# A change to a kernel

A Trainium2 kernel in raw Bass. Each change is traced through the code before it is run; then its result is given, and at the end why.

## The inputs

From the reference program:

~~~python
kernel_name = 'mk_seq_postln_d1_jaxref_r8_65ff3b'
~~~

The reference program's inputs, by name, type and shape:

~~~text
L0_attn_hidden_states: float32 [2, 1024, 128]
L0_attn_Wq: float32 [128, 128]
L0_attn_bq: float32 [128]
L0_attn_Wk: float32 [128, 128]
L0_attn_bk: float32 [128]
L0_attn_Wv: float32 [128, 128]
L0_attn_bv: float32 [128]
L0_ffn_ln1_g: float32 [128]
L0_ffn_ln1_b: float32 [128]
L0_ffn_ln2_g: float32 [128]
L0_ffn_ln2_b: float32 [128]
L0_ffn_wq: float32 [128, 128]
L0_ffn_bq: float32 [128]
L0_ffn_wk: float32 [128, 128]
L0_ffn_bk: float32 [128]
L0_ffn_wv: float32 [128, 128]
L0_ffn_bv: float32 [128]
L0_ffn_wo: float32 [128, 128]
L0_ffn_bo: float32 [128]
L0_ffn_gate_w: float32 [128, 8]
L0_ffn_gate_b: float32 [8]
L0_ffn_w1: float32 [8, 128, 512]
L0_ffn_b1: float32 [8, 512]
L0_ffn_w2: float32 [8, 512, 128]
L0_ffn_b2: float32 [8, 128]
~~~

## The kernel

This version passes the check below. Parts that the changes do not touch are left out, as marked.

~~~python
from contextlib import ExitStack
import numpy as np
import concourse.bass as bass
from concourse import mybir
ALU = mybir.AluOpType
ACT = mybir.ActivationFunctionType
AX_X = mybir.AxisListType.X
F32 = mybir.dt.float32
BF16 = mybir.dt.bfloat16
P = 128
B, SEQ, HS = 2, 1024, 128
H, D = 16, 8
BLK = 64
TT = SEQ // P
G = B * TT
E, F = 8, 512
FC = F // P
PAIRS = H // 2
UNITS = B * PAIRS
UB = 4
SLOT = 64
MROW = 6 * D
SCALE = float(np.float32(1.0 / np.sqrt(D)))
EPS = 1e-5
Q_HI, Q_MID, Q_LO = (0, 3, 1), (3, 2, 1), (5, 1, 1)
K_HI, K_HI2, K_MID, K_LO = (0, 2, 3), (5, 1, 1), (1, 2, 3), (2, 1, 1)
def block_col(i):
    return BLK * {0: 0, SEQ // BLK - 1: 1, 1: SEQ // BLK - 1}.get(i, i)
def mm(bank, rows, col, left, right):
    return dict(bank=bank, rows=rows, col=col, left=left, right=right)
ALL, LOW, UPP = (0, P), (0, BLK), (BLK, P)
class Layer:
    pass
def full_layer():
    L = Layer()
# ... lines 36 to 55 left out
def block_layer():
    L = Layer()
# ... lines 58 to 156 left out
    S, acts = L.slots, []
# ... lines 158 to 166 left out
    shared, before = {}, None
# ... lines 168 to 180 left out
def build(nc, x, Wq, bq, Wk, bk, Wv, bv, ln1_g, ln1_b, ln2_g, ln2_b, fwq, fbq, fwk, fbk, fwv, fbv, fwo, fbo,
          gate_w, gate_b, w1, b1, w2, b2, out):
    LAYERS = [mark_ends(block_layer()), mark_ends(full_layer())]
    PLANS = [plan(L) for L in LAYERS]
    with ExitStack() as ctx:
        def sb(name, shape, dt=F32):
            return ctx.enter_context(nc.sbuf_tensor(name, shape, dt))
        def pb(name, shape, dt=F32):
            return ctx.enter_context(nc.psum_tensor(name, shape, dt))
        def sem(name):
            return ctx.enter_context(nc.semaphore(name))
        X = sb("X", [P, G, HS])
        X1 = sb("X1", [P, G, HS])
        CTX = sb("CTX", [P, TT, B, H * D])
        XT = sb("XT", [P, G * P])
        QKV = sb("QKV", [P, G, 2 * HS])
        VST = sb("VST", [P, TT, B, H * D])
        QK = sb("QK", [P, 2, TT, B, H, SLOT], BF16)
        WQKV = sb("WQKV", [P, 3 * HS])
        WF = sb("WF", [P, 3 * HS])
        BIAS = sb("BIAS", [P, 2, 3 * HS])
        WO = sb("WO", [P, HS])
        GW = sb("GW", [P, E])
        ROWS = sb("ROWS", [P, 5, HS])
        GB = sb("GB", [P, E])
        B1R = sb("B1R", [E * FC, P])
        B1T = sb("B1T", [P, E * FC])
        B2 = sb("B2", [E, HS])
        IDF = sb("IDF", [P, P])
        IDB = sb("IDB", [P, P], BF16)
        QT = [sb(f"QT{i}", [P, SEQ], BF16) for i in range(UB)]
        KT = [sb(f"KT{i}", [P, 2, SEQ], BF16) for i in range(UB)]
        VB = [sb(f"VB{i}", [P, 3, TT, 2, 32]) for i in range(2)]
        PR = sb("PR", [P, 13, 512])
        NM = [sb(f"NM{i}", [P, 2 * TT]) for i in range(2)]
        NR = [sb(f"NR{i}", [P, 2 * TT]) for i in range(2)]
        MS = [sb(f"MS{i}", [P, 2, 3, TT], BF16) for i in range(2)]
        MT = [sb(f"MT{i}", [6 * TT, P], BF16) for i in range(2)]
        OS = sb("OS", [P, 512])
        WRAW = OS[:, 0:3 * HS].rearrange("p (i c) -> p i c", i=3)
        RS = sb("RS", [P, 2 * TT])
        ST = sb("ST", [P, G, 6])
        MV = sb("MV", [P, G, 2])
        VE = sb("VE", [P, G])
        SD = sb("SD", [P, G])
        RD = sb("RD", [P, G])
        LG = sb("LG", [P, G, E])
        LE = sb("LE", [P, G, E])
        LM = sb("LM", [P, G])
        OH = sb("OH", [P, G, E])
        OHT = VST[0:E].rearrange("p t b c -> p (t b c)")
        RANK = sb("RANK", [P, E])
        W1 = [sb(f"W1_{i}", [P, F]) for i in range(2)]
        W2 = [sb(f"W2_{i}", [P, FC, HS]) for i in range(2)]
        MID = [PR[:, 4 * i:4 * i + 4, :] for i in range(2)]
        MOE = CTX[:].rearrange("p t b c -> p (t b) c")
        HN2 = QKV[:].rearrange("p g c -> p (g c)")[:, 0:G * HS].rearrange("p (g c) -> p g c", g=G)
        PM = [pb(f"PM{i}", [P, 1024]) for i in range(2)]
        PE = [pb(f"PE{i}", [P, 512]) for i in range(2)]
        PO = pb("PO", [P, 512])
        PX = pb("PX", [P, 512])
        PXB = PX[:].bitcast(BF16)
        PMR = [PM[i // 2][:, 512 * (i % 2):512 * (i % 2) + 512] for i in range(4)]
        s_x = sem("s_x"); s_w = sem("s_w"); s_small = sem("s_small"); s_out = sem("s_out")
        s_ident = sem("s_ident"); s_init = sem("s_init"); s_const = sem("s_const"); s_rank = sem("s_rank")
        s_wt = sem("s_wt"); s_wready = sem("s_wready"); s_bscaled = sem("s_bscaled")
        s_src = sem("s_src")
        s_xt = sem("s_xt"); s_xte = sem("s_xte")
        s_proj = sem("s_proj"); s_proje = sem("s_proje")
        s_hi = sem("s_hi"); s_rem = sem("s_rem"); s_mid = sem("s_mid"); s_lo = sem("s_lo")
        s_trans = sem("s_trans"); s_qk = sem("s_qk")
# ... lines 252 to 254 left out
        s_av = sem("s_av"); s_oe = sem("s_oe"); s_ot = sem("s_ot"); s_rs = sem("s_rs"); s_ctx = sem("s_ctx")
        s_dve = sem("s_dve")
        s_var = sem("s_var"); s_std = sem("s_std")
        s_wo = sem("s_wo"); s_gate = sem("s_gate"); s_oh = sem("s_oh"); s_oht = sem("s_oht")
        s_ohte = sem("s_ohte"); s_b2m = sem("s_b2m"); s_b2e = sem("s_b2e")
        s_hid = sem("s_hid"); s_mida = sem("s_mida"); s_midv = sem("s_midv"); s_y = sem("s_y"); s_ye = sem("s_ye")
        s_we = [sem(f"s_we{i}") for i in range(2)]
        s_fin = sem("s_fin")
        NCONST = UB + 3 * TT + E
        NX = [len(L.exp_tiles) for L in LAYERS]
        NMX = [len(L.max_steps) for L in LAYERS]
        NAV = [len(L.av_groups) for L in LAYERS]
        BX = [0, UNITS * NX[0]]
        BM = [0, UNITS * NMX[0]]
        BA = [0, UNITS * NAV[0]]
        BU = [0, UNITS]
# ... lines 271 to 273 left out
        def run(eng, li, do):
            (head, body, tail), rounds, _ = PLANS[li]
            for kind, u, k in head:
                do(kind, u, u, k)
            with eng.Fori(0, rounds) as r:
                for kind, u, k in body:
                    do(kind, u, r * UB + u, k)
            for kind, u, k in tail:
                do(kind, u + 0, u, k)
        def unit_cols(t, u, n):
            return t[:, bass.ds(u * n, n)]
        block = ctx.enter_context(nc.Block())
        @block.sync
        def _(sp):
# ... lines 288 to 296 left out
            for i, v in enumerate((bq, bk, bv, fbq, fbk, fbv)):
                sp.dma_start(BIAS[:, i // 3, (i % 3) * HS:(i % 3 + 1) * HS], v.partition_broadcast(P)).then_inc(s_w, 16)
            for i, w in enumerate((fwq, fwk, fwv)):
                sp.dma_start(WF[:, i * HS:(i + 1) * HS], w[:, :]).then_inc(s_small, 16)
            sp.dma_start(WO[:], fwo[:, :]).then_inc(s_small, 16)
            sp.dma_start(GW[:], gate_w[:, :]).then_inc(s_small, 16)
            sp.dma_start(GB[:], gate_b.partition_broadcast(P)).then_inc(s_small, 16)
            for i, v in enumerate((ln1_g, ln1_b, ln2_g, ln2_b, fbo)):
                sp.dma_start(ROWS[:, i, :], v.partition_broadcast(P)).then_inc(s_small, 16)
            sp.dma_start(B1R[:], b1.rearrange("e (c f) -> (e c) f", f=P)).then_inc(s_small, 16)
            sp.dma_start(B2[:], b2[:, :]).then_inc(s_small, 16)
            for e in range(2):
                sp.dma_start(W1[e][:], w1[e]).then_inc(s_we[e], 16)
                sp.dma_start(W2[e][:], w2[e].rearrange("(c f) n -> f c n", f=P)).then_inc(s_we[e], 16)
            for li in range(2):
                def do(kind, u0, u, k, li=li):
                    if kind == "MT":
                        sp.wait_ge(s_mte, BU[li] + u + 1)
                        for h in range(2):
                            for part in range(3):
                                r = (h * 3 + part) * TT
                                row = h * SLOT + MROW + part
                                sp.dma_start(QT[u0 % UB][row:row + 1, :].rearrange("o (t q) -> o t q", t=TT),
                                             MT[u0 % 2][r:r + TT, :]).then_inc(s_mrow, 16)
                run(sp, li, do)
            with sp.Fori(0, E // 2 - 1) as r:
                for i in range(2):
                    e = r * 2 + (i + 2)
                    sp.wait_ge(s_y, r * (2 * 4) + (4 * (i + 1) + 2))
                    sp.dma_start(W1[i][:], w1[bass.ds(e, 1)].rearrange("o h f -> (o h) f")).then_inc(s_we[i], 16)
                    sp.dma_start(W2[i][:], w2[bass.ds(e, 1)].rearrange("o (c f) n -> (o f) c n", f=P)).then_inc(s_we[i], 16)
            for b in range(B):
                g = b * TT
                sp.wait_ge(s_fin, (b + 1) * TT)
                ob = out[b]
                sp.dma_start(ob[P:7 * P, :].rearrange("(j p) c -> p j c", p=P), X1[:, g + 1:g + 7, :]).then_inc(s_out, 16)
                for t, half, blk in ((0, 0, 0), (0, 1, 15), (7, 0, 14), (7, 1, 1)):
                    sp.dma_start(ob[blk * BLK:(blk + 1) * BLK, :],
                                 X1[half * BLK:(half + 1) * BLK, g + t, :]).then_inc(s_out, 16)
            sp.wait_ge(s_out, 16 * 5 * B)
        @block.gpsimd
        def _(pool):
            nc.gpsimd.memset(IDF[:], 0.0).then_inc(s_rank, 1)
            nc.gpsimd.memset(IDB[:], 0.0).then_inc(s_rank, 1)
            pool.wait_ge(s_rank, 2)
            for t in (IDF, IDB):
                nc.gpsimd.affine_select(out=t[:], in_=t[:], compare_op=ALU.not_equal, fill=1.0, base=0,
                                        pattern=[[-1, P]], channel_multiplier=1).then_inc(s_ident, 1)
            pool.wait_ge(s_ident, 2)
            n = 0
            for i in range(2):
                for kind, rows in enumerate((ALL, ALL, LOW, UPP)):
                    if kind == 0:
                        nc.gpsimd.memset(VB[i][:], 0.0).then_inc(s_init, 1)
                    else:
                        nc.gpsimd.memset(VB[i][rows[0]:rows[1], kind - 1, :, :, D:D + 1], 1.0).then_inc(s_init, 1)
                    n += 1
                    pool.wait_ge(s_init, n)
            for li, L in enumerate(LAYERS):
                def do(kind, u0, u, k, li=li, L=L):
# ... lines 357 to 369 left out
                    if kind == "MT":
# ... lines 371 to 377 left out
                        nc.gpsimd.tensor_copy(m[:, :, 0, :], a3).then_inc(s_split, 1)
                        pool.wait_ge(s_split, c + 1)
                        nc.gpsimd.tensor_tensor(r3, a3, m[:, :, 0, :], ALU.subtract).then_inc(s_split, 1)
                        pool.wait_ge(s_split, c + 2)
                        pool.nop(nofuse=True)
                        nc.gpsimd.tensor_copy(m[:, :, 1, :], r3).then_inc(s_split, 1)
                        pool.wait_ge(s_split, c + 3)
                        nc.gpsimd.tensor_tensor(m[:, :, 2, :], r3, m[:, :, 1, :], ALU.subtract).then_inc(s_split, 1)
                run(pool, li, do)
        @block.scalar
        def _(act):
            act.wait_ge(s_wt, 3)
            nc.scalar.mul(WQKV[:, 0:HS], PX[:, 0:HS], SCALE).then_inc(s_wready, 1)
            nc.scalar.copy(WQKV[:, HS:3 * HS], PX[:, HS:3 * HS]).then_inc(s_wready, 1)
            act.wait_ge(s_w, 16 * 9)
            for i in range(2):
                nc.scalar.mul(BIAS[:, i, 0:HS], BIAS[:, i, 0:HS], SCALE).then_inc(s_bscaled, 1)
            def project(li):
                for q in range(G // 4):
                    act.wait_ge(s_xt, 4 * li + q + 1)
                    nc.scalar.copy(XT[:, q * 512:(q + 1) * 512], PE[q % 2][:]).then_inc(s_xte, 1)
                for q in range(G // 4):
                    b, t0 = divmod(4 * q, TT)
                    act.wait_ge(s_proje, 2 * (G * li + 4 * q + 4))
                    src = [QKV[:, 4 * q:4 * q + 4, w * HS:(w + 1) * HS] for w in range(2)]
                    for w, (s0, n, st) in ((0, Q_HI), (1, K_HI), (1, K_HI2)):
                        for t in range(4):
                            o = QK[:, w, t0 + t, b, :, :]
                            o = o[:, :, 0:MROW].rearrange("p h (s d) -> p h s d", d=D)[:, :, s0:s0 + (n - 1) * st + 1:st, :]
                            i = src[w][:, t, :].rearrange("p (h d) -> p h d", d=D).unsqueeze(2).broadcast_to([P, H, n, D])
                            nc.scalar.copy(o, i).then_inc(s_hi, 1)
                    act.wait_ge(s_rem, 8 * (4 * li + q + 1))
                    for w, (s0, n, st) in ((0, Q_MID), (1, K_MID)):
                        for t in range(4):
                            o = QK[:, w, t0 + t, b, :, :]
                            o = o[:, :, 0:MROW].rearrange("p h (s d) -> p h s d", d=D)[:, :, s0:s0 + (n - 1) * st + 1:st, :]
                            i = src[w][:, t, :].rearrange("p (h d) -> p h d", d=D).unsqueeze(2).broadcast_to([P, H, n, D])
                            nc.scalar.copy(o, i).then_inc(s_mid, 1)
            for li, L in enumerate(LAYERS):
                if li == 1:
                    for n in range(2):
                        act.wait_ge(s_var, n + 1)
                        nc.scalar.activation(SD[:], VE[:], ACT.Sqrt).then_inc(s_std, 1)
                    act.wait_ge(s_small, 16 * 13)
                    nc.scalar.mul(WF[:, 0:HS], WF[:, 0:HS], SCALE).then_inc(s_wready, 1)
                project(li)
                def do(kind, u0, u, k, li=li, L=L):
                    if kind == "K":
                        wait(act, s_sc, BX[li] + (u - UB + 1) * NX[li] if not isinstance(u, int) or u >= UB
                             else BX[li])
                        act.wait_ge(s_trans, 2 * BU[li] + 2 * u + 1)
                        for h in range(2):
                            r = slice(h * SLOT, (h + 1) * SLOT)
                            nc.scalar.copy(KT[u0 % UB][r, h, :], PXB[r, :]).then_inc(s_qk, 1)
                    if kind == "Q":
                        act.wait_ge(s_trans, 2 * BU[li] + 2 * u + 2)
                        nc.scalar.copy(QT[u0 % UB][:], PXB).then_inc(s_qk, 1)
                    if kind == "EXP":
                        n = L.exp_tiles[k]["n"]
                        count = BX[li] + u * NX[li] + k
                        act.wait_ge(s_sc, count + 1)
                        e = k - L.ring
                        du = 0
                        while e < 0:
                            e += NX[li]
                            du -= 1
                        g = [i for i, gr in enumerate(L.av_groups) if gr["last"] >= e][0]
                        if li == 1 and isinstance(u, int) and u == 0 and k == 0:
                            act.wait_ge(s_av, BA[1])
                        if not isinstance(u, int) or u + du >= 0:
                            act.wait_ge(s_av, BA[li] + (u + du) * NAV[li] + g + 1)
                        nc.scalar.activation(PR[:, k % L.ring, 0:n], PE[(u0 * NX[li] + k) % 2][:, 0:n],
                                             ACT.Exp).then_inc(s_exp, 1)
                run(act, li, do)
            for n in range(2):
                for q in range(G // 4):
                    act.wait_ge(s_xt, 8 + 4 * n + q + 1)
                    nc.scalar.copy(XT[:, q * 512:(q + 1) * 512], PE[q % 2][:]).then_inc(s_xte, 1)
                if n == 0:
                    act.wait_ge(s_wt, 4)
                    nc.scalar.copy(B1T[:], PX[:, 0:E * FC]).then_inc(s_wready, 1)
                    act.wait_ge(s_var, 3)
                    nc.scalar.activation(SD[:], VE[:], ACT.Sqrt).then_inc(s_std, 1)
            for q in range(G // 4):
                act.wait_ge(s_oht, q + 1)
                nc.scalar.copy(OHT[:, q * 512:(q + 1) * 512], PE[q % 2][0:E, :]).then_inc(s_ohte, 1)
            act.wait_ge(s_wready, 4)
            act.nop(nofuse=True).then_inc(s_mida, 1)
            with act.Fori(0, E // 2) as r:
                for i in range(2):
                    for c in range(4):
                        for f in (0, 2):
                            n = (r * 2 + i) * 4 + c
                            act.wait_ge(s_hid, n * 4 + f + 1)
                            act.wait_ge(s_y, n + 1)
                            act.nop(nofuse=True)
                            nc.scalar.activation(MID[c % 2][:, f, :], PMR[f], ACT.Relu,
                                                 bias=B1T[:, bass.ds((r * 2 + i) * FC + f, 1)]).then_inc(s_mida, 1)
            act.wait_ge(s_var, 4)
            nc.scalar.activation(SD[:], VE[:], ACT.Sqrt).then_inc(s_std, 1)
        @block.vector
        def _(dve):
            chain = [0]
            def link(ins):
                chain[0] += 1
                ins.then_inc(s_dve, 1)
                dve.wait_ge(s_dve, chain[0])
            def step(ins):
                chain[0] += 1
                ins.then_inc(s_dve, 1)
            for i in range(UB):
                nc.vector.memset(KT[i][:], 0.0).then_inc(s_const, 1)
            for w in range(2):
                for t in range(TT):
                    nc.vector.memset(QK[:, w, t, :, :, MROW:SLOT], 0.0).then_inc(s_const, 1)
            dve.wait_ge(s_const, UB + 2 * TT)
            for t in range(TT):
                nc.vector.memset(QK[:, 1, t, :, :, MROW:MROW + 3], 1.0).then_inc(s_const, 1)
            for e in range(E):
                nc.vector.memset(RANK[:, e:e + 1], float(E - e)).then_inc(s_const, 1)
            dve.wait_ge(s_const, NCONST)
            def project(li):
                bias = BIAS[:, li, :]
                dve.wait_ge(s_bscaled, 2)
                for g in range(G):
                    b, t = divmod(g, TT)
                    ps = PMR[g % 4]
                    dve.wait_ge(s_proj, G * li + g + 1)
                    if li == 1 and g == 0:
                        dve.wait_ge(s_v, 3 * UNITS)
                    nc.vector.tensor_tensor(QKV[:, g, :], ps[:, 0:2 * HS], bias[:, 0:2 * HS], ALU.add).then_inc(s_proje, 1)
                    nc.vector.tensor_tensor(VST[:, t, b, :], ps[:, 2 * HS:3 * HS], bias[:, 2 * HS:3 * HS],
                                            ALU.add).then_inc(s_proje, 1)
                for q in range(G // 4):
                    b, t0 = divmod(4 * q, TT)
                    dve.wait_ge(s_proje, 2 * (G * li + 4 * q + 4))
                    dve.wait_ge(s_hi, 12 * (4 * li + q + 1))
                    for t in range(4):
                        for w in range(2):
                            s = QKV[:, 4 * q + t, w * HS:(w + 1) * HS].rearrange("p (h d) -> p h d", d=D)
                            nc.vector.tensor_tensor(s, s, QK[:, w, t0 + t, b, :, 0:D], ALU.subtract).then_inc(s_rem, 1)
                    dve.wait_ge(s_mid, 8 * (4 * li + q + 1))
                    for t in range(4):
                        for w, lo, md in ((0, Q_LO[0], Q_MID[0]), (1, K_LO[0], K_MID[0])):
                            s = QKV[:, 4 * q + t, w * HS:(w + 1) * HS].rearrange("p (h d) -> p h d", d=D)
                            nc.vector.tensor_tensor(QK[:, w, t0 + t, b, :, lo * D:(lo + 1) * D], s,
                                                    QK[:, w, t0 + t, b, :, md * D:(md + 1) * D],
                                                    ALU.subtract).then_inc(s_lo, 1)
            def norm(src, dst, n, fin=None):
                for g in range(G):
                    step(nc.vector.bn_stats(ST[:, g, :], src[:, g, :]))
                dve.wait_ge(s_dve, chain[0])
                for g in range(G):
                    step(nc.vector.bn_aggr(MV[:, g, :], ST[:, g, :]))
                dve.wait_ge(s_dve, chain[0])
                nc.vector.tensor_scalar(VE[:], MV[:, :, 1], EPS, None, ALU.add).then_inc(s_var, 1)
                dve.wait_ge(s_std, n)
                link(nc.vector.reciprocal(RD[:], SD[:]))
                for g in range(G):
                    ins = nc.vector.tensor_scalar(dst[:, g, :], src[:, g, :], MV[:, g, 0:1], RD[:, g:g + 1],
                                                  ALU.subtract, ALU.mult)
                    if fin is None:
                        step(ins)
                    else:
                        ins.then_inc(fin, 1)
                if fin is None:
                    dve.wait_ge(s_dve, chain[0])
            def affine(dst, k):
                link(nc.vector.tensor_tensor(dst, dst, ROWS[:, k:k + 1, :].broadcast_to([P, G, HS]), ALU.mult))
                nc.vector.tensor_tensor(dst, dst, ROWS[:, k + 1:k + 2, :].broadcast_to([P, G, HS]),
                                        ALU.add).then_inc(s_src, 1)
            for li, L in enumerate(LAYERS):
                if li == 1:
                    dve.wait_ge(s_x, 16 * 10)
                    dve.wait_ge(s_ctx, 2 * UNITS)
                    xv = X[:].rearrange("p (b t) c -> p t b c", b=B)
                    for b in range(B):
                        link(nc.vector.tensor_tensor(xv[:, :, b, :], xv[:, :, b, :], CTX[:, :, b, :], ALU.add))
                    norm(X, X1, 1)
                    norm(X1, X, 2)
                    dve.wait_ge(s_small, 16 * 13)
                    affine(X[:], 0)
                project(li)
                def do(kind, u0, u, k, li=li, L=L):
# ... lines 562 to 614 left out
            nc.vector.tensor_tensor(OH[:], LE[:], LM[:].unsqueeze(2).broadcast_to([P, G, E]),
                                    ALU.is_equal).then_inc(s_oh, 1)
            dve.wait_ge(s_oh, 1)
            for q in range(4):
                dve.wait_ge(s_b2m, q + 1)
                for t in range(4):
                    nc.vector.tensor_copy(MOE[:, 4 * q + t, :], PMR[q][:, t * P:(t + 1) * P]).then_inc(s_ye, 1)
            dve.wait_ge(s_wready, 4)
            ye = PE
            dve.nop(nofuse=True).then_inc(s_midv, 1)
            with dve.Fori(0, E // 2) as r:
                for i in range(2):
                    for c in range(4):
                        n = (r * 2 + i) * 4 + c
                        for f in (1, 3):
                            dve.wait_ge(s_hid, n * 4 + f + 1)
                            dve.wait_ge(s_y, n + 1)
                            nc.vector.tensor_scalar(MID[c % 2][:, f, :], PMR[f],
                                                    B1T[:, bass.ds((r * 2 + i) * FC + f, 1)], 0.0,
                                                    ALU.add, ALU.max).then_inc(s_midv, 1)
                        dve.wait_ge(s_y, n + 3)
                        dve.wait_ge(s_ye, n * 4 + 4)
                        for t in range(4):
                            g = 4 * c + t
                            nc.vector.scalar_tensor_tensor(
                                out=MOE[:, g, :], in0=ye[c % 2][:, t * P:(t + 1) * P],
                                scalar=OH[:, g, bass.ds(r * 2 + i, 1)], in1=MOE[:, g, :],
                                op0=ALU.mult, op1=ALU.add).then_inc(s_ye, 1)
            dve.wait_ge(s_ye, G + E * G)
            link(nc.vector.tensor_tensor(X[:], X[:], X1[:], ALU.add))
            link(nc.vector.tensor_tensor(X[:], X[:], MOE, ALU.add))
            norm(X, X1, 4, s_fin)
        @block.tensor
        def _(pe):
            pe.wait_ge(s_ident, 2)
            pe.wait_ge(s_w, 16 * 9)
            for i in range(3):
                pe.transpose(PX[:, i * P:(i + 1) * P], WRAW[:, i, :], IDF[:]).then_inc(s_wt, 1)
            def transposes(n, src):
                for q in range(G // 4):
# ... lines 655 to 659 left out
            def project(li):
                if li == 0:
                    pe.wait_ge(s_x, 160)
                else:
                    pe.wait_ge(s_src, 1)
                transposes(li, lambda g: X[:, g, :])
                pe.wait_ge(s_wready, 2 + li)
                w = WQKV if li == 0 else WF
                if li == 1:
                    pe.wait_ge(s_small, 16 * 13)
                for g in range(G):
                    pe.wait_ge(s_xte, 4 * li + g // 4 + 1)
                    if g >= 4:
                        pe.wait_ge(s_proje, 2 * (G * li + g - 3))
                    pe.matmul(PMR[g % 4][:, 0:3 * HS], XT[:, g * P:(g + 1) * P], w[:], start=True,
                              stop=True).then_inc(s_proj, 1)
                pe.wait_ge(s_lo, 8 * 4 * (li + 1))
                pe.wait_ge(s_mid, 8 * 4 * (li + 1))
                if li == 0:
                    pe.wait_ge(s_const, NCONST)
# ... lines 680 to 752 left out
            for g in range(G):
# ... lines 754 to 756 left out
                if g % 4 == 3:
                    ins.then_inc(s_wo, 1)
            pe.transpose(PX[:, 0:E * FC], B1R[:], IDF[0:E * FC, 0:E * FC]).then_inc(s_wt, 1)
            pe.wait_ge(s_src, 2)
            transposes(3, lambda g: HN2[:, g, :])
            for g in range(G):
                pe.wait_ge(s_xte, 12 + g // 4 + 1)
                ins = pe.matmul(PO[:, g * E:(g + 1) * E], XT[:, g * P:(g + 1) * P], GW[:], start=True, stop=True)
            ins.then_inc(s_gate, 1)
            pe.wait_ge(s_oh, 1)
            for q in range(4):
                if q >= 2:
                    pe.wait_ge(s_ohte, q - 1)
                for t in range(4):
                    ins = pe.transpose(PE[q % 2][0:E, t * P:(t + 1) * P], OH[:, 4 * q + t, :], IDF[:])
                ins.then_inc(s_oht, 1)
            for q in range(4):
                pe.wait_ge(s_ohte, q + 1)
                for t in range(4):
                    g = 4 * q + t
                    ins = pe.matmul(PMR[q][:, t * P:(t + 1) * P], OHT[:, g * P:(g + 1) * P], B2[:], start=True, stop=True)
                ins.then_inc(s_b2m, 1)
            pe.nop(nofuse=True).then_inc(s_y, 2)
            pe.wait_ge(s_ye, G)
            pe.wait_ge(s_wready, 4)
            with pe.Fori(0, E // 2) as r:
                for i in range(2):
                    for c in range(4):
                        n = (r * 2 + i) * 4 + c
                        if c == 0:
                            pe.wait_ge(s_we[i], 32 * r + 32)
                        pe.wait_ge(s_mida, n * 2 + 1)
                        pe.wait_ge(s_midv, n * 2 + 1)
                        for f in range(FC):
                            pe.matmul(PMR[f], W1[i][:, f * P:(f + 1) * P], XT[:, c * 512:(c + 1) * 512],
                                      start=True, stop=True).then_inc(s_hid, 1)
                        pe.wait_ge(s_ye, n * 4 + 12)
                        pe.wait_ge(s_mida, n * 2 + 3)
                        pe.wait_ge(s_midv, n * 2 + 3)
                        for t in range(4):
                            for f in range(FC):
                                ins = pe.matmul(PE[c % 2][:, t * P:(t + 1) * P], MID[c % 2][:, f, t * P:(t + 1) * P],
                                                W2[i][:, f, :], start=(f == 0), stop=(f == FC - 1))
                        ins.then_inc(s_y, 1)
_INS = ['hidden_states', 'Wq', 'bq', 'Wk', 'bk', 'Wv', 'bv']
_FFN = ['ln1_g', 'ln1_b', 'ln2_g', 'ln2_b', 'wq', 'bq', 'wk', 'bk', 'wv', 'bv', 'wo', 'bo', 'gate_w', 'gate_b',
        'w1', 'b1', 'w2', 'b2']
_NAMES = ['L0_attn_' + n for n in _INS] + ['L0_ffn_' + n for n in _FFN]
def kernel(**inputs):
# ... lines 806 to 811 left out
    for name in _NAMES:
        a = _np.ascontiguousarray(inputs[name])
        arrays[f"in_{name}_dram"] = a
        args.append(nc.dram_tensor(f"in_{name}_dram", a.shape, _mybir.dt.from_np(a.dtype), kind="ExternalInput").ap())
    args.append(nc.dram_tensor("out_0_dram", (B, SEQ, HS), F32, kind="ExternalOutput").ap())
# ... lines 817 to 820 left out
~~~

## The check

Each version is built for the chip and then run in the instruction-level simulator with its race detector on. The run must end, and the outputs must be finite and agree with the reference within bounds. A version can fail by a data race, a semaphore race, a deadlock, NaN or inf, wrong values, a read of memory that it has not written, or a refusal by the build. The simulator fills memory that was never written with NaN and refuses most reads of bytes that still belong to an earlier tile. The race detector takes semaphore waits and drains, with what follows from them, as order. Queue order serves between TensorE's matmuls and transposes, except in the row-tile case below; on another engine it does not order a compute instruction's write after an earlier compute instruction's read, whatever the distance. It also counts as data races, when nothing orders them, two engines on one PSUM bank and 32-partition quadrant, reads included; two matmuls from different row tiles of one tiling mode into one bank and quadrant; and two Pool instructions in which different Q7 cores both read or both write the same 16 partitions, the cores being counted from each operand's start partition. A wait on an engine's compute instruction covers its earlier compute instructions. Most reads of SBUF or PSUM bytes last written under another tensor's name are refused, padding included.

## Change 1, to the kernel above

~~~diff
--- before.py
+++ after.py
@@ -17,6 +17,7 @@
 FC = F // P
 PAIRS = H // 2
 UNITS = B * PAIRS
+SLOTS = G + E
 UB = 4
 SLOT = 64
 MROW = 6 * D
@@ -205,7 +206,6 @@
         GB = sb("GB", [P, E])
         B1R = sb("B1R", [E * FC, P])
         B1T = sb("B1T", [P, E * FC])
-        B2 = sb("B2", [E, HS])
         IDF = sb("IDF", [P, P])
         IDB = sb("IDB", [P, P], BF16)
         QT = [sb(f"QT{i}", [P, SEQ], BF16) for i in range(UB)]
@@ -228,18 +228,45 @@
         LE = sb("LE", [P, G, E])
         LM = sb("LM", [P, G])
         OH = sb("OH", [P, G, E])
-        OHT = VST[0:E].rearrange("p t b c -> p (t b c)")
         RANK = sb("RANK", [P, E])
-        W1 = [sb(f"W1_{i}", [P, F]) for i in range(2)]
-        W2 = [sb(f"W2_{i}", [P, FC, HS]) for i in range(2)]
-        MID = [PR[:, 4 * i:4 * i + 4, :] for i in range(2)]
+        PREF = sb("PREF", [P, G, E])
+        CUM = [sb(f"CUM{i}", [P, G, E]) for i in range(2)]
+        TOT = sb("TOT", [P, G, E])
+        TL = sb("TL", [P, E])
+        EN = [sb(f"EN{i}", [P, E]) for i in range(2)]
+        S128 = sb("S128", [P, E])
+        POSF = sb("POSF", [P, G])
+        POS = sb("POS", [P, G], mybir.dt.uint32)
+        EJF = sb("EJF", [P, SLOTS])
+        EJ = sb("EJ", [P, SLOTS], mybir.dt.int32)
+        CMP = sb("CMP", [P, SLOTS, E])
+        JC = sb("JC", [P, SLOTS])
+        KC = sb("KC", [P, G])
+        TRI = sb("TRI", [P, P])
+        ONES = sb("ONES", [P, P])
+        free = QK[:].rearrange("p w t b h s -> p (w t b h s)").bitcast(F32)
+        W1A = free[:, 0:E * F].rearrange("p (e f) -> p e f", e=E)
+        W2A = free[:, E * F:2 * E * F].rearrange("p (e n) -> p e n", n=HS)
+        B2A = free[:, 2 * E * F:2 * E * F + E * HS].rearrange("p (e n) -> p e n", n=HS)
+        o = 2 * E * F + E * HS
+        XSB = free[:, o:o + SLOTS * HS].rearrange("p (s n) -> p s n", n=HS)
+        YSB = free[:, o + SLOTS * HS:o + 2 * SLOTS * HS].rearrange("p (s n) -> p s n", n=HS)
+        H1 = [PR[:, i, :] for i in range(3)]
+        HT = [PR[:, 3 + i, :] for i in range(3)]
+        XST = PR[:, 6:6 + SLOTS // 4, :].rearrange("p a b -> p (a b)")
+        XC = PR[:, 12, 0:3 * P]
         MOE = CTX[:].rearrange("p t b c -> p (t b) c")
+        ZERO = VST[:].rearrange("p t b c -> p (t b) c")
+        XS = nc.dram_tensor("sorted_rows", (SLOTS * P, HS), F32).ap()
+        YS = nc.dram_tensor("sorted_results", (SLOTS * P, HS), F32).ap()
         HN2 = QKV[:].rearrange("p g c -> p (g c)")[:, 0:G * HS].rearrange("p (g c) -> p g c", g=G)
         PM = [pb(f"PM{i}", [P, 1024]) for i in range(2)]
         PE = [pb(f"PE{i}", [P, 512]) for i in range(2)]
         PO = pb("PO", [P, 512])
         PX = pb("PX", [P, 512])
         PXB = PX[:].bitcast(BF16)
+        YB = [PE[0][:, 0:HS], PE[1][:, 0:HS], PM[0][:, 0:HS]]
+        TB = [PX, PO, PM[1][:, 512:1024]]
         PMR = [PM[i // 2][:, 512 * (i % 2):512 * (i % 2) + 512] for i in range(4)]
         s_x = sem("s_x"); s_w = sem("s_w"); s_small = sem("s_small"); s_out = sem("s_out")
         s_ident = sem("s_ident"); s_init = sem("s_init"); s_const = sem("s_const"); s_rank = sem("s_rank")
@@ -255,10 +282,11 @@
         s_av = sem("s_av"); s_oe = sem("s_oe"); s_ot = sem("s_ot"); s_rs = sem("s_rs"); s_ctx = sem("s_ctx")
         s_dve = sem("s_dve")
         s_var = sem("s_var"); s_std = sem("s_std")
-        s_wo = sem("s_wo"); s_gate = sem("s_gate"); s_oh = sem("s_oh"); s_oht = sem("s_oht")
-        s_ohte = sem("s_ohte"); s_b2m = sem("s_b2m"); s_b2e = sem("s_b2e")
-        s_hid = sem("s_hid"); s_mida = sem("s_mida"); s_midv = sem("s_midv"); s_y = sem("s_y"); s_ye = sem("s_ye")
-        s_we = [sem(f"s_we{i}") for i in range(2)]
+        s_wo = sem("s_wo"); s_gate = sem("s_gate"); s_oh = sem("s_oh")
+        s_count = sem("s_count"); s_pos = sem("s_pos"); s_zero = sem("s_zero"); s_zeroed = sem("s_zeroed")
+        s_tri = sem("s_tri"); s_jc = sem("s_jc"); s_we = sem("s_we"); s_scat = sem("s_scat"); s_xs = [sem(f"s_xs{i}") for i in range(SLOTS // 8)]
+        s_xc = sem("s_xc"); s_h = sem("s_h"); s_he = sem("s_he"); s_ht = sem("s_ht"); s_hta = sem("s_hta"); s_htv = sem("s_htv")
+        s_y = sem("s_y"); s_ye = sem("s_ye"); s_ys = sem("s_ys"); s_back = sem("s_back")
         s_fin = sem("s_fin")
         NCONST = UB + 3 * TT + E
         NX = [len(L.exp_tiles) for L in LAYERS]
@@ -304,10 +332,10 @@
             for i, v in enumerate((ln1_g, ln1_b, ln2_g, ln2_b, fbo)):
                 sp.dma_start(ROWS[:, i, :], v.partition_broadcast(P)).then_inc(s_small, 16)
             sp.dma_start(B1R[:], b1.rearrange("e (c f) -> (e c) f", f=P)).then_inc(s_small, 16)
-            sp.dma_start(B2[:], b2[:, :]).then_inc(s_small, 16)
-            for e in range(2):
-                sp.dma_start(W1[e][:], w1[e]).then_inc(s_we[e], 16)
-                sp.dma_start(W2[e][:], w2[e].rearrange("(c f) n -> f c n", f=P)).then_inc(s_we[e], 16)
+            sp.wait_ge(s_zero, 1)
+            for i in range(SLOTS // 8):
+                sp.dma_start(XS[i * 8 * P:(i + 1) * 8 * P, :].rearrange("(s p) n -> p s n", p=P),
+                             ZERO[:, 0:8, :]).then_inc(s_zeroed, 16)
             for li in range(2):
                 def do(kind, u0, u, k, li=li):
                     if kind == "MT":
@@ -319,12 +347,19 @@
                                 sp.dma_start(QT[u0 % UB][row:row + 1, :].rearrange("o (t q) -> o t q", t=TT),
                                              MT[u0 % 2][r:r + TT, :]).then_inc(s_mrow, 16)
                 run(sp, li, do)
-            with sp.Fori(0, E // 2 - 1) as r:
-                for i in range(2):
-                    e = r * 2 + (i + 2)
-                    sp.wait_ge(s_y, r * (2 * 4) + (4 * (i + 1) + 2))
-                    sp.dma_start(W1[i][:], w1[bass.ds(e, 1)].rearrange("o h f -> (o h) f")).then_inc(s_we[i], 16)
-                    sp.dma_start(W2[i][:], w2[bass.ds(e, 1)].rearrange("o (c f) n -> (o f) c n", f=P)).then_inc(s_we[i], 16)
+            sp.wait_ge(s_trans, 4 * UNITS)
+            sp.dma_start(W1A, w1.rearrange("e h f -> h e f")).then_inc(s_we, 16)
+            sp.dma_start(W2A, w2.rearrange("e (c f) n -> f (e c) n", f=P)).then_inc(s_we, 16)
+            sp.dma_start(B2A, b2.rearrange("e n -> (e n)").partition_broadcast(P).rearrange("p (e n) -> p e n", n=HS)
+                         ).then_inc(s_we, 16)
+            sp.wait_ge(s_scat, 16 * G)
+            for i in range(SLOTS // 8):
+                sp.dma_start(XSB[:, 8 * i:8 * i + 8, :],
+                             XS[i * 8 * P:(i + 1) * 8 * P, :].rearrange("(s p) n -> p s n", p=P)).then_inc(s_xs[i], 16)
+            for i in range(SLOTS // 3):
+                sp.wait_ge(s_ye, 3 * (i + 1) + 3)
+                sp.dma_start(YS[i * 3 * P:(i + 1) * 3 * P, :].rearrange("(s p) n -> p s n", p=P),
+                             YSB[:, 3 * i:3 * i + 3, :]).then_inc(s_ys, 16)
             for b in range(B):
                 g = b * TT
                 sp.wait_ge(s_fin, (b + 1) * TT)
@@ -342,6 +377,15 @@
             for t in (IDF, IDB):
                 nc.gpsimd.affine_select(out=t[:], in_=t[:], compare_op=ALU.not_equal, fill=1.0, base=0,
                                         pattern=[[-1, P]], channel_multiplier=1).then_inc(s_ident, 1)
+            nc.gpsimd.memset(ONES[:], 1.0).then_inc(s_tri, 1)
+            nc.gpsimd.memset(TRI[:], 1.0).then_inc(s_tri, 1)
+            pool.wait_ge(s_tri, 2)
+            nc.gpsimd.affine_select(out=TRI[:], in_=TRI[:], compare_op=ALU.is_gt, fill=0.0, base=0,
+                                    pattern=[[1, P]], channel_multiplier=-1).then_inc(s_tri, 1)
+            for j in range(SLOTS):
+                nc.gpsimd.memset(JC[:, j:j + 1], float(j)).then_inc(s_jc, 1)
+            pool.wait_ge(s_jc, SLOTS)
+            nc.gpsimd.tensor_scalar(KC[:], JC[:, 0:G], float(P), None, ALU.mult).then_inc(s_jc, 1)
             pool.wait_ge(s_ident, 2)
             n = 0
             for i in range(2):
@@ -384,6 +428,23 @@
                         pool.wait_ge(s_split, c + 3)
                         nc.gpsimd.tensor_tensor(m[:, :, 2, :], r3, m[:, :, 1, :], ALU.subtract).then_inc(s_split, 1)
                 run(pool, li, do)
+            pool.wait_ge(s_pos, 1)
+            pool.wait_ge(s_zeroed, 16 * (SLOTS // 8))
+            for g in range(G):
+                pool.indirect_dma_start(out=XS, out_offset=bass.IndirectOffsetOnAxis(ap=POS[:, g:g + 1], axis=0),
+                                        in_=HN2[:, g, :], in_offset=None).then_inc(s_scat, 16)
+            pool.wait_ge(s_xte, 16 + SLOTS // 4)
+            with pool.Fori(0, SLOTS // 3) as r:
+                for i in range(3):
+                    n = r * 3 + i
+                    pool.wait_ge(s_h, n + 1)
+                    pool.nop(nofuse=True)
+                    nc.gpsimd.tensor_copy(XC[:, i * P:(i + 1) * P], XST[:, bass.ds(n * P, P)]).then_inc(s_xc, 1)
+            pool.wait_ge(s_ys, 16 * (SLOTS // 3))
+            for g in range(G):
+                pool.indirect_dma_start(out=MOE[:, g, :], out_offset=None, in_=YS,
+                                        in_offset=bass.IndirectOffsetOnAxis(ap=POS[:, g:g + 1], axis=0)
+                                        ).then_inc(s_back, 16)
         @block.scalar
         def _(act):
             act.wait_ge(s_wt, 3)
@@ -418,7 +479,7 @@
                     for n in range(2):
                         act.wait_ge(s_var, n + 1)
                         nc.scalar.activation(SD[:], VE[:], ACT.Sqrt).then_inc(s_std, 1)
-                    act.wait_ge(s_small, 16 * 13)
+                    act.wait_ge(s_small, 16 * 12)
                     nc.scalar.mul(WF[:, 0:HS], WF[:, 0:HS], SCALE).then_inc(s_wready, 1)
                 project(li)
                 def do(kind, u0, u, k, li=li, L=L):
@@ -458,21 +519,28 @@
                     nc.scalar.copy(B1T[:], PX[:, 0:E * FC]).then_inc(s_wready, 1)
                     act.wait_ge(s_var, 3)
                     nc.scalar.activation(SD[:], VE[:], ACT.Sqrt).then_inc(s_std, 1)
-            for q in range(G // 4):
-                act.wait_ge(s_oht, q + 1)
-                nc.scalar.copy(OHT[:, q * 512:(q + 1) * 512], PE[q % 2][0:E, :]).then_inc(s_ohte, 1)
+            for q in range(SLOTS // 4):
+                act.wait_ge(s_xt, 16 + q + 1)
+                nc.scalar.copy(XST[:, q * 512:(q + 1) * 512], PE[q % 2][:]).then_inc(s_xte, 1)
+            act.nop(nofuse=True).then_inc(s_he, 3)
+            act.nop(nofuse=True).then_inc(s_hta, 6)
             act.wait_ge(s_wready, 4)
-            act.nop(nofuse=True).then_inc(s_mida, 1)
-            with act.Fori(0, E // 2) as r:
-                for i in range(2):
-                    for c in range(4):
-                        for f in (0, 2):
-                            n = (r * 2 + i) * 4 + c
-                            act.wait_ge(s_hid, n * 4 + f + 1)
-                            act.wait_ge(s_y, n + 1)
-                            act.nop(nofuse=True)
-                            nc.scalar.activation(MID[c % 2][:, f, :], PMR[f], ACT.Relu,
-                                                 bias=B1T[:, bass.ds((r * 2 + i) * FC + f, 1)]).then_inc(s_mida, 1)
+            act.wait_ge(s_pos, 2)
+            with act.Fori(0, SLOTS // 3) as r:
+                e = [act.value_load(EJ[0:1, bass.ds(r * 3 + i, 1)], min_val=0, max_val=E - 1) for i in range(3)]
+                for i in range(3):
+                    n = r * 3 + i
+                    act.wait_ge(s_h, n + 4)
+                    act.wait_ge(s_ht, n + 1)
+                    nc.scalar.copy(H1[i], PMR[i]).then_inc(s_he, 1)
+                for i in range(3):
+                    n = r * 3 + i
+                    act.wait_ge(s_ht, n + 4)
+                    act.wait_ge(s_y, n + 1)
+                    for f in (2, 3):
+                        act.nop(nofuse=True)
+                        nc.scalar.activation(HT[i][:, f * P:(f + 1) * P], TB[i][:, f * P:(f + 1) * P], ACT.Relu,
+                                             bias=B1T[:, bass.ds(e[i] * FC + f, 1)]).then_inc(s_hta, 1)
             act.wait_ge(s_var, 4)
             nc.scalar.activation(SD[:], VE[:], ACT.Sqrt).then_inc(s_std, 1)
         @block.vector
@@ -485,6 +553,7 @@
             def step(ins):
                 chain[0] += 1
                 ins.then_inc(s_dve, 1)
+            nc.vector.memset(ZERO, 0.0).then_inc(s_zero, 1)
             for i in range(UB):
                 nc.vector.memset(KT[i][:], 0.0).then_inc(s_const, 1)
             for w in range(2):
@@ -503,8 +572,11 @@
                     b, t = divmod(g, TT)
                     ps = PMR[g % 4]
                     dve.wait_ge(s_proj, G * li + g + 1)
-                    if li == 1 and g == 0:
-                        dve.wait_ge(s_v, 3 * UNITS)
+                    if g == 0:
+                        if li == 1:
+                            dve.wait_ge(s_v, 3 * UNITS)
+                        else:
+                            dve.wait_ge(s_zeroed, 16 * (SLOTS // 8))
                     nc.vector.tensor_tensor(QKV[:, g, :], ps[:, 0:2 * HS], bias[:, 0:2 * HS], ALU.add).then_inc(s_proje, 1)
                     nc.vector.tensor_tensor(VST[:, t, b, :], ps[:, 2 * HS:3 * HS], bias[:, 2 * HS:3 * HS],
                                             ALU.add).then_inc(s_proje, 1)
@@ -555,7 +627,7 @@
                         link(nc.vector.tensor_tensor(xv[:, :, b, :], xv[:, :, b, :], CTX[:, :, b, :], ALU.add))
                     norm(X, X1, 1)
                     norm(X1, X, 2)
-                    dve.wait_ge(s_small, 16 * 13)
+                    dve.wait_ge(s_small, 16 * 12)
                     affine(X[:], 0)
                 project(li)
                 def do(kind, u0, u, k, li=li, L=L):
@@ -615,33 +687,60 @@
             nc.vector.tensor_tensor(OH[:], LE[:], LM[:].unsqueeze(2).broadcast_to([P, G, E]),
                                     ALU.is_equal).then_inc(s_oh, 1)
             dve.wait_ge(s_oh, 1)
-            for q in range(4):
-                dve.wait_ge(s_b2m, q + 1)
-                for t in range(4):
-                    nc.vector.tensor_copy(MOE[:, 4 * q + t, :], PMR[q][:, t * P:(t + 1) * P]).then_inc(s_ye, 1)
+            dve.wait_ge(s_count, 2)
+            dve.wait_ge(s_jc, SLOTS + 1)
+            step(nc.vector.tensor_copy(PREF[:], PO[:, 0:G * E].rearrange("p (g e) -> p g e", e=E)))
+            step(nc.vector.tensor_copy(TOT[:], PX[:, 0:G * E].rearrange("p (g e) -> p g e", e=E)))
+            link(nc.vector.tensor_copy(CUM[0][:], PX[:, 0:G * E].rearrange("p (g e) -> p g e", e=E)))
+            a, b_ = CUM
+            for d in (1, 2, 4, 8):
+                step(nc.vector.tensor_copy(b_[:, 0:d, :], a[:, 0:d, :]))
+                link(nc.vector.tensor_tensor(b_[:, d:, :], a[:, d:, :], a[:, :G - d, :], ALU.add))
+                a, b_ = b_, a
+            cmp_ = CMP[:].rearrange("p s e -> p (s e)")[:, 0:E * G].rearrange("p (e g) -> p e g", e=E)
+            link(nc.vector.tensor_tensor(cmp_, a[:, G - 1, :].unsqueeze(2).broadcast_to([P, E, G]),
+                                         KC[:].unsqueeze(1).broadcast_to([P, E, G]), ALU.is_gt))
+            link(nc.vector.tensor_reduce(TL[:], cmp_, AX_X, ALU.add))
+            link(nc.vector.tensor_copy(EN[0][:], TL[:]))
+            c, d_ = EN
+            for d in (1, 2, 4):
+                step(nc.vector.tensor_copy(d_[:, 0:d], c[:, 0:d]))
+                link(nc.vector.tensor_tensor(d_[:, d:], c[:, d:], c[:, :E - d], ALU.add))
+                c, d_ = d_, c
+            link(nc.vector.tensor_tensor(S128[:], c[:], TL[:], ALU.subtract))
+            link(nc.vector.tensor_scalar(S128[:], S128[:], float(P), None, ALU.mult))
+            link(nc.vector.tensor_tensor(PREF[:], PREF[:], a[:], ALU.add))
+            link(nc.vector.tensor_tensor(PREF[:], PREF[:], TOT[:], ALU.subtract))
+            link(nc.vector.tensor_tensor(PREF[:], PREF[:], S128[:].unsqueeze(1).broadcast_to([P, G, E]), ALU.add))
+            link(nc.vector.tensor_tensor(PREF[:], PREF[:], OH[:], ALU.mult))
+            link(nc.vector.tensor_reduce(POSF[:], PREF[:], AX_X, ALU.add))
+            nc.vector.tensor_copy(POS[:], POSF[:]).then_inc(s_pos, 1)
+            link(nc.vector.tensor_tensor(CMP[:], c[:].unsqueeze(1).broadcast_to([P, SLOTS, E]),
+                                         JC[:].unsqueeze(2).broadcast_to([P, SLOTS, E]), ALU.is_le))
+            link(nc.vector.tensor_reduce(EJF[:], CMP[:], AX_X, ALU.add))
+            nc.vector.tensor_scalar(EJ[:], EJF[:], float(E - 1), None, ALU.min).then_inc(s_pos, 1)
+            dve.wait_ge(s_pos, 2)
+            link(nc.vector.tensor_tensor(X[:], X[:], X1[:], ALU.add))
             dve.wait_ge(s_wready, 4)
-            ye = PE
-            dve.nop(nofuse=True).then_inc(s_midv, 1)
-            with dve.Fori(0, E // 2) as r:
-                for i in range(2):
-                    for c in range(4):
-                        n = (r * 2 + i) * 4 + c
-                        for f in (1, 3):
-                            dve.wait_ge(s_hid, n * 4 + f + 1)
-                            dve.wait_ge(s_y, n + 1)
-                            nc.vector.tensor_scalar(MID[c % 2][:, f, :], PMR[f],
-                                                    B1T[:, bass.ds((r * 2 + i) * FC + f, 1)], 0.0,
-                                                    ALU.add, ALU.max).then_inc(s_midv, 1)
-                        dve.wait_ge(s_y, n + 3)
-                        dve.wait_ge(s_ye, n * 4 + 4)
-                        for t in range(4):
-                            g = 4 * c + t
-                            nc.vector.scalar_tensor_tensor(
-                                out=MOE[:, g, :], in0=ye[c % 2][:, t * P:(t + 1) * P],
-                                scalar=OH[:, g, bass.ds(r * 2 + i, 1)], in1=MOE[:, g, :],
-                                op0=ALU.mult, op1=ALU.add).then_inc(s_ye, 1)
-            dve.wait_ge(s_ye, G + E * G)
-            link(nc.vector.tensor_tensor(X[:], X[:], X1[:], ALU.add))
+            dve.wait_ge(s_we, 48)
+            dve.nop(nofuse=True).then_inc(s_htv, 6)
+            dve.nop(nofuse=True).then_inc(s_ye, 3)
+            with dve.Fori(0, SLOTS // 3) as r:
+                e = [dve.value_load(EJ[0:1, bass.ds(r * 3 + i, 1)], min_val=0, max_val=E - 1) for i in range(3)]
+                for i in range(3):
+                    n = r * 3 + i
+                    dve.wait_ge(s_ht, n + 4)
+                    dve.wait_ge(s_y, n + 1)
+                    for f in (0, 1):
+                        nc.vector.tensor_scalar(HT[i][:, f * P:(f + 1) * P], TB[i][:, f * P:(f + 1) * P],
+                                                B1T[:, bass.ds(e[i] * FC + f, 1)], 0.0,
+                                                ALU.add, ALU.max).then_inc(s_htv, 1)
+                for i in range(3):
+                    n = r * 3 + i
+                    dve.wait_ge(s_y, n + 4)
+                    nc.vector.tensor_tensor(YSB[:, bass.ds(n, 1), :], YB[i].unsqueeze(1),
+                                            B2A[:, bass.ds(e[i], 1), :], ALU.add).then_inc(s_ye, 1)
+            dve.wait_ge(s_back, 16 * G)
             link(nc.vector.tensor_tensor(X[:], X[:], MOE, ALU.add))
             norm(X, X1, 4, s_fin)
         @block.tensor
@@ -666,7 +765,7 @@
                 pe.wait_ge(s_wready, 2 + li)
                 w = WQKV if li == 0 else WF
                 if li == 1:
-                    pe.wait_ge(s_small, 16 * 13)
+                    pe.wait_ge(s_small, 16 * 12)
                 for g in range(G):
                     pe.wait_ge(s_xte, 4 * li + g // 4 + 1)
                     if g >= 4:
@@ -764,40 +863,50 @@
                 ins = pe.matmul(PO[:, g * E:(g + 1) * E], XT[:, g * P:(g + 1) * P], GW[:], start=True, stop=True)
             ins.then_inc(s_gate, 1)
             pe.wait_ge(s_oh, 1)
-            for q in range(4):
-                if q >= 2:
-                    pe.wait_ge(s_ohte, q - 1)
+            pe.wait_ge(s_tri, 3)
+            oh = OH[:].rearrange("p g e -> p (g e)")
+            pe.matmul(PO[:, 0:G * E], TRI[:], oh, start=True, stop=True).then_inc(s_count, 1)
+            pe.matmul(PX[:, 0:G * E], ONES[:], oh, start=True, stop=True).then_inc(s_count, 1)
+            for q in range(SLOTS // 4):
+                pe.wait_ge(s_xs[q // 2], 16)
+                pe.wait_ge(s_xte, 16 + q - 1)
                 for t in range(4):
-                    ins = pe.transpose(PE[q % 2][0:E, t * P:(t + 1) * P], OH[:, 4 * q + t, :], IDF[:])
-                ins.then_inc(s_oht, 1)
-            for q in range(4):
-                pe.wait_ge(s_ohte, q + 1)
-                for t in range(4):
-                    g = 4 * q + t
-                    ins = pe.matmul(PMR[q][:, t * P:(t + 1) * P], OHT[:, g * P:(g + 1) * P], B2[:], start=True, stop=True)
-                ins.then_inc(s_b2m, 1)
-            pe.nop(nofuse=True).then_inc(s_y, 2)
-            pe.wait_ge(s_ye, G)
-            pe.wait_ge(s_wready, 4)
-            with pe.Fori(0, E // 2) as r:
-                for i in range(2):
-                    for c in range(4):
-                        n = (r * 2 + i) * 4 + c
-                        if c == 0:
-                            pe.wait_ge(s_we[i], 32 * r + 32)
-                        pe.wait_ge(s_mida, n * 2 + 1)
-                        pe.wait_ge(s_midv, n * 2 + 1)
-                        for f in range(FC):
-                            pe.matmul(PMR[f], W1[i][:, f * P:(f + 1) * P], XT[:, c * 512:(c + 1) * 512],
-                                      start=True, stop=True).then_inc(s_hid, 1)
-                        pe.wait_ge(s_ye, n * 4 + 12)
-                        pe.wait_ge(s_mida, n * 2 + 3)
-                        pe.wait_ge(s_midv, n * 2 + 3)
-                        for t in range(4):
-                            for f in range(FC):
-                                ins = pe.matmul(PE[c % 2][:, t * P:(t + 1) * P], MID[c % 2][:, f, t * P:(t + 1) * P],
-                                                W2[i][:, f, :], start=(f == 0), stop=(f == FC - 1))
-                        ins.then_inc(s_y, 1)
+                    ins = pe.transpose(PE[q % 2][:, t * P:(t + 1) * P], XSB[:, 4 * q + t, :], IDF[:])
+                ins.then_inc(s_xt, 1)
+            pe.wait_ge(s_xte, 16 + SLOTS // 4)
+            pe.wait_ge(s_pos, 2)
+            pe.wait_ge(s_we, 48)
+            pe.nop(nofuse=True).then_inc(s_ht, 3)
+            pe.nop(nofuse=True).then_inc(s_y, 3)
+            pe.nop(nofuse=True).then_inc(s_h, 3)
+            with pe.Fori(0, SLOTS // 3) as r:
+                e = [pe.value_load(EJ[0:1, bass.ds(r * 3 + i, 1)], min_val=0, max_val=E - 1) for i in range(3)]
+                for i in range(3):
+                    n = r * 3 + i
+                    pe.wait_ge(s_he, n + 1)
+                    if i == 0:
+                        pe.wait_ge(s_ye, n + 3)
+                    pe.wait_ge(s_xc, n + 1)
+                    pe.matmul(PMR[i], XC[:, i * P:(i + 1) * P], W1A[:, bass.ds(e[i], 1), :].rearrange("p o f -> p (o f)"),
+                              start=True, stop=True).then_inc(s_h, 1)
+                for i in range(3):
+                    n = r * 3 + i
+                    pe.wait_ge(s_he, n + 4)
+                    pe.wait_ge(s_hta, n * 2 + 2)
+                    pe.wait_ge(s_htv, n * 2 + 2)
+                    for f in range(FC):
+                        ins = pe.transpose(TB[i][:, f * P:(f + 1) * P], H1[i][:, f * P:(f + 1) * P], IDF[:])
+                    ins.then_inc(s_ht, 1)
+                for i in range(3):
+                    n = r * 3 + i
+                    pe.wait_ge(s_hta, n * 2 + 8)
+                    pe.wait_ge(s_htv, n * 2 + 8)
+                    pe.wait_ge(s_ye, n + 1)
+                    for f in range(FC):
+                        ins = pe.matmul(YB[i], HT[i][:, f * P:(f + 1) * P],
+                                        W2A[:, bass.ds(e[i] * FC + f, 1), :].rearrange("p o n -> p (o n)"),
+                                        start=(f == 0), stop=(f == FC - 1))
+                    ins.then_inc(s_y, 1)
 _INS = ['hidden_states', 'Wq', 'bq', 'Wk', 'bk', 'Wv', 'bv']
 _FFN = ['ln1_g', 'ln1_b', 'ln2_g', 'ln2_b', 'wq', 'bq', 'wk', 'bk', 'wv', 'bv', 'wo', 'bo', 'gate_w', 'gate_b',
         'w1', 'b1', 'w2', 'b2']
~~~

### Trace

**Step 1. Hunks.**
- `SLOTS = G + E` = 24. B2, W1, W2, MID and the OHT view go away.
- New SBUF tensors: PREF, CUM, TOT, TL, EN, S128, POSF, POS, EJF, EJ, CMP, JC, KC, TRI, ONES.
- New views: W1A, W2A, B2A, XSB, YSB on QK; H1, HT, XST, XC on PR; ZERO on VST.
- New DRAM tensors XS and YS. New PSUM views: YB on PE0, PE1, PM0; TB on PX, PO and the upper half of PM1.
- Semaphores are replaced, and `s_small` waits go from 13 to 12.
- SP: zero fill of XS, weight loads, XS readback, YS stores.
- Pool: TRI, ONES, JC, KC, scatter, XC copies, gather.
- ACT: XST evacuation, then an 8-trip loop with H1 copies and Relu on f = 2, 3.
- DVE: ZERO memset, a `s_zeroed` wait, position arithmetic, then an 8-trip loop with bias and max on f = 0, 1, and the YSB adds.
- PE: two counting matmuls, 24 transposes, then an 8-trip loop.

**Step 2. Space and views.** QK holds 2·8·2·16·64 = 32768 bf16, or 16384 fp32. The views use 4096 + 4096 + 1024 + 3072 + 3072 = 15360, so they fit. In PR, H1 takes rows 0–2, HT 3–5, XST 6–11 (3072 columns = 24·128), and XC is in row 12. SBUF shrinks: about 8.7 KB leaves and about 4.5 KB arrives. All views keep the names QK, PR and VST, so no bytes change owner.

**Step 3. `s_small`.** Increments are 3 (WF) + WO + GW + GB + 5 + B1R = 12. The waits for `16 * 12` agree.

**Step 4. Zero fill.** DVE memsets ZERO and increments `s_zero`. SP waits on it, and three DMAs read VST. DVE waits for `s_zeroed` 48 before its first VST write in layer 0. Pool waits for the same 48 before scattering into XS. Closed.

**Step 5. Are the positions right?** The select keeps TRI where i − p > 0, so `TRI.T @ oh` is the exclusive prefix within a group. CUM after d = 1, 2, 4, 8 is inclusive over 16 groups, and subtracting TOT makes it exclusive. TL counts g in 0..15 with total > 128g, which is ceil(total/128). EN is inclusive over 8 experts, and S128 = 128·(c − TL) is the start row. At most 16 + 7 = 23 tiles are used, within 24. EJ counts experts whose end is ≤ j and is capped at 7. The arithmetic holds.

**Step 6. Does the counting matmul into PX race with ACT's B1T copy?** ACT copies PX to B1T before its n = 1 evacuations, which bring `s_xte` to 16. PE waited for 12 + 3 + 1 = 16 in the gate loop, and this covers the earlier copy. PO's gate logits are consumed before `s_oh` 1. Closed by those two waits.

**Step 7. QK reuse.** SP waits for `s_trans` 4·UNITS = 64. Each unit has two `s_trans` increments in each of two layers, so PE's reads of QK are past. XS readbacks wait for `s_scat` 256. YS stores wait for `s_ye` 3(i+1)+3: 6 at i = 0, and 27 at i = 7, equal to 3 + 24. The gather waits for `s_ys` 128.

**Step 8. Loop, first stage.** Initial values are h 3, he 3, ht 3, y 3, ye 3, hta 6 and htv 6. At n = 0 PE needs he 1, ye 3 and xc 1. Pool needs h 1, met by the nop, and copies XC. The matmul into PMR[0] brings h to 4. ACT needs h 4 and ht 1, and copies H1, bringing he to 4. At n = 12, PE needs he 13 = 3 + 10, which is item 9's copy, so ACT has left that bank. At n = 21, ye 24 means all 21 earlier items are added, protecting the PM0 bank shared by PMR[0] and YB[2]. No cycle appears.

**Step 9. Second stage.** At n = 0 PE waits for he 4, hta 2 and htv 2, and transposes four blocks into TB[0] = PX. The last gives ht 4. At n = 12 it needs hta and htv 26 = 6 + 20, so both readers have left item 9. PE is therefore kept apart from each reader of the bank.

**Step 10. Are the two readers of TB[i] kept apart from each other?** ACT runs
`act.wait_ge(s_ht, n + 4)`, `act.wait_ge(s_y, n + 1)`, then reads `TB[i][:, f * P:(f + 1) * P]` for f = 2, 3.
DVE runs
`dve.wait_ge(s_ht, n + 4)`, `dve.wait_ge(s_y, n + 1)`, then reads the same `TB[i]` for f = 0, 1.
PX is `[P, 512]` fp32, 2048 bytes, exactly one bank. At n = 0 both wait for ht 4 and y 1. Then ACT reads PX columns 256–511 and DVE reads 0–255, on all four quadrants. The columns differ but the bank is one. The Trainium skill's page "PSUM — Partial Sum Buffer" says that any two different engines on one bank and quadrant collide, two reads on disjoint columns included.

**Step 11. Can another wait order them?** ACT increments only `s_hta` here, and DVE only `s_htv`. Both are waited on by PE alone, and PE's waits for 2n + 8 come after both reads. ACT never waits on `s_htv`, nor DVE on `s_hta`. A path through PE from one reader's item n to the other's item n would need a new ht for n, which was issued before either read. At n = 12 both wait for ht 16 and y 13; at n = 23 for ht 27 and y 24. The pair is unordered on every trip. The removed code split f over PMR[0], PMR[2] on ACT and PMR[1], PMR[3] on DVE, four different banks. The new layout puts all four f in one bank.

**Step 12. Remaining places.** In the third stage, y matmuls wait for hta and htv 2n + 8, both halves of HT, and for ye n + 1. DVE reads YB after y n + 4. The PM0 bank was left by ACT at he n + 4 before YB[2] is written. The Pool copies touch SBUF only, which GpSimd may do. EJ loads follow `s_pos` 2 on all three engines. These hold.

**Step 13. Weighing.** The routing, counts and buffer reuse close. The one fault is two engines reading one PSUM bank with nothing between them, present for all 24 items and independent of data. No earlier stop is found. The forecast is a data race reported at TB[0], ACT against DVE.

Verdict before the run: it fails with a data race (chance of passing: 4 in 100).

### Result

The version failed with a data race.

~~~text
PsumBankConflict: PSUM bank conflict (core 0): DVE READ(PX) and the earlier Activation READ(PX) both use PSUM bank 7, partitions 0-31, and nothing orders them: the earlier instruction is Activation instruction #1011 and engine DVE is only synchronized with Activation instructions through #1008.
Prior Instruction I-3164 : ACT Activation out=[dt.float32@PR_set+1792:[[6656, 128], [1, 128]]] in=[dt.float32@PX_set+256:[[512, 128], [1, 128]], dt.float32@B1T_set:R[Activation_tmp_3162][[32, 128], [1, 1]], 1, 0] func=ActivationFunctionType.Relu  update:S[s_hta]++1
Current Instruction I-4902 : DVE TensorScalarPtr out=[dt.float32@PR_set+1536:[[6656, 128], [1, 128]]] in=[dt.float32@PX_set:[[512, 128], [1, 128]], dt.float32@B1T_set:R[DVE_tmp_4907][[32, 128], [1, 1]], 0] op0=AluOpType.add reverse0=False op1=AluOpType.max reverse1=False apply_transpose=False is_tensor_scalar_addr=False is_scalar_tensor_tensor=False is_tensor_tensor_scan=False negate_second_output=False  update:S[s_htv]++1
~~~

## Trying a fix

Step 10 found this fault: PX is TB[0]. The earlier read, ACT #1011 from column 256, is f = 2; the DVE read from column 0 is f = 0. DVE's order ends at #1008. The repair is to make one reader wait for the other, for PO and PM1's TB[2] too.

~~~diff
--- before.py
+++ after.py
@@ -732,4 +732,5 @@
                     dve.wait_ge(s_ht, n + 4)
                     dve.wait_ge(s_y, n + 1)
+                    dve.wait_ge(s_hta, n * 2 + 8)
                     for f in (0, 1):
                         nc.vector.tensor_scalar(HT[i][:, f * P:(f + 1) * P], TB[i][:, f * P:(f + 1) * P],
~~~

s_hta starts at 6 and gains two per item, so 2n + 8 means that ACT has left TB[i] for item n. PE rewrites that bank only after DVE's s_htv, so the next ACT read follows too. ACT's Relu needs no DVE step of its own item, so no cycle forms, and one engine makes all the increments. The remaining risk is a second fault hidden in the loop, routing or gather; the printed waits close there. Chance of passing: 86 in 100.

The patched version passed the check.

The run confirms that one wait before DVE's reads closes the conflict and that no later fault stops the check; the patched version was not run on a chip. The patch cures the fault: DVE reads `TB[i]` only after ACT's two reads of that item. It gives up the two engines' overlap within an item, but ACT may still work on the next item's bank. No other printed place needs mending.

## Why change 1 failed

The rule comes from the check and from the Trainium skill's "PSUM — Partial Sum Buffer": two engines must not use one PSUM bank and quadrant at once, reads and disjoint columns included.

Before the change `PMR[0]` and `PMR[2]` for ACT and `PMR[1]` and `PMR[3]` for DVE lay in separate banks.

On a chip, overlapping reads raise `PSUM_COLLISION`, status 1004, and mostly return wrong data.

The trace in hindsight. Steps 10 and 11 decided it and hold. The first finds both readers behind equal waits; the second excludes a path through PE.

The patched version keeps the routing arithmetic, the QK reuse and the YS stores unchanged, so their closures also stand in the simulator. Step 7's two `s_trans` increments per unit rest partly on left-out PE lines, and are likely from ACT's `s_trans` waits. Step 6's claim that PO's gate logits are consumed before `s_oh` 1 also rests on left-out DVE lines. The trace named no second fault, and the run showed none.

To carry over. When a change puts accesses of two engines, reads included, into one PSUM bank and 32-partition quadrant, check that a wait or a chain of waits orders them against each other, since disjoint columns do not, nor do waits of a third engine that come after both.
